# A change to a kernel

A Trainium2 kernel in raw Bass. Each change is traced through the code before it is run; then its result is given, and at the end why.

## The inputs

From the reference program:

~~~python
kernel_name = 'mk_gnn_ffn_d1_gnn_r16_9cabc9'
~~~

The reference program's inputs, by name, type and shape:

~~~text
x: float32 [625, 1024]
src: int32 [10625]
dst: int32 [10625]
L0_gnn_W_self0: float32 [1024, 1024]
L0_gnn_W_neigh0: float32 [1024, 1024]
L0_gnn_b0: float32 [1024]
L0_gnn_W_self1: float32 [1024, 1024]
L0_gnn_W_neigh1: float32 [1024, 1024]
L0_gnn_b1: float32 [1024]
L0_ffn_gate_w: float32 [8, 1024]
L0_ffn_experts_gate_up: float32 [8, 2816, 1024]
L0_ffn_experts_down: float32 [8, 1024, 1408]
L0_ffn_shared_gate_w: float32 [176, 1024]
L0_ffn_shared_up_w: float32 [176, 1024]
L0_ffn_shared_down_w: float32 [1024, 176]
L0_ffn_shared_expert_gate_w: float32 [1, 1024]
~~~

## The kernel

This version passes the check below. Parts that the changes do not touch are left out, as marked.

~~~python
import numpy as np
import concourse.bass as bass
from concourse import mybir
from contextlib import ExitStack, contextmanager
F32 = mybir.dt.float32
F32R = mybir.dt.float32r
F16 = mybir.dt.float16
I32 = mybir.dt.int32
ALU = mybir.AluOpType
ACT = mybir.ActivationFunctionType
AX = mybir.AxisListType
N = 625
TP = 125
NT = 5
D = 1024
KC = 8
NE = 8
# ... lines 18 to 20 left out
NB = 5
YROWS = 2 * N + NB * 128
UNIT = 2048
NRAW = 4
NHL = 2
EPS = 1e-5
class Counter:
    def __init__(self, sem, step=1):
        self.sem, self.step, self.n = sem, step, 0
    def now(self):
        return (self.sem, self.n)
class Engine:
    def __init__(self, sem):
        self.main = Counter(sem)
        self.ops = []
        self.top = self.ops
        self.seen = {}
        self.regs = None
    def wait(self, *tokens):
        for sem, n in tokens:
            if n > self.seen.get(id(sem), 0):
                self.seen[id(sem)] = n
                self.ops.append(lambda e, s=sem, v=n: e.wait_ge(s, v))
    def run(self, fn):
        self.ops.append(fn)
    def do(self, fn, counter=None):
        c = counter or self.main
        c.n += c.step
        self.ops.append(lambda e, s=c.sem, k=c.step: fn(e).then_inc(s, k))
        return (c.sem, c.n)
# ... lines 51 to 71 stand in the diff
        go(self.top)
def build(nc, x, src, dst, b0, b1, wn0, ws0, wn1, ws1, gate, sgu, sd, wgu, wd, out):
    ctx = ExitStack()
    with ctx:
# ... lines 76 to 79 left out
        ident = sb("ident", [128, 128], F32)
        iota = sb("iota", [128, 640], F16)
        tri = sb("tri", [128, 128], F16)
        ones16 = sb("ones16", [128, 128], F16)
        zero16 = sb("zero16", [128, 128], F16)
        ones = sb("ones", [128, 128], F32)
        before = sb("before", [128, NE, NE], F32)
# ... lines 87 to 89 left out
        tokid = sb("tokid", [128, NT], F16)
# ... lines 91 to 116 left out
        posm = sb("posm", [128, NT, NE], F32)
# ... lines 118 to 129 left out
        idx = sb("idx", [128, NE * NB], I32)
        raw = [sb(f"raw{i}", [128, UNIT], F32) for i in range(NRAW)]
        wh = [sb(f"wh{i}", [128, UNIT], F32R) for i in range(NHL)]
        wl = [sb(f"wl{i}", [128, UNIT], F32R) for i in range(NHL)]
        base = (nc.sbuf_base + 31) // 32 * 32
        def at(name, shape, dt, offset):
            return nc.alloc_sbuf_tensor_at(name, shape, dt, offset=base + offset)
        R1, R2, RA, XR, RX = 0, 40960, 81920, 107520, 128000
# ... lines 138 to 141 left out
        x1 = at("x1", [128, NT, D], F32, R2)
        h1 = at("h1", [128, NT, D], F32, R2 + 20480)
# ... lines 144 to 151 left out
        a32 = at("a32", [128, NT, 640], F32, XR)
        dinv = at("dinv", [128, 640], F32, XR + 12800)
        srci = at("srci", [128, EC], I32, XR + 16384)
        dsti = at("dsti", [128, EC], I32, XR + 16736)
        xres = at("xres", [128, NT, D], F32, XR)
        ohs = [at(f"ohs{i}", [128, 640], F16, RX + 2560 * i) for i in range(3)]
        ohd = [at(f"ohd{i}", [128, 640], F16, RX + 2560 * i + 1280) for i in range(3)]
        r32 = [at(f"r32{i}", [128, 640], F32, RX + 2560 * i) for i in range(2)]
        b1t = at("b1t", [1, D], F32, RX + 5120)
        x2 = [at(f"x2{i}", [128, D], F32, RX + 4096 * i) for i in range(2)]
        hsTh = at("hsTh", [128, 2, 640], F32R, RA)
# ... lines 163 to 180 stand in the diff
        at("end", [128, 8], F32, RX + 9216)
        ps = ctx.enter_context(nc.psum_tensor("ps", [128, 4096], F32))
        def bank(k):
            return ps[:, 512 * k:512 * k + 512]
        x2d = nc.dram_tensor("x2d", [N, D], F32, kind="Internal").ap()
        yd = nc.dram_tensor("yd", [YROWS, D], F32, kind="Internal").ap()
        accd = nc.dram_tensor("accd", [N, D], F32, kind="Internal").ap()
        pe, act, dve, pool, sp = (Engine(sem(f"s_{n}")) for n in ("pe", "act", "dve", "pool", "sp"))
        def dma_counter(name):
            return Counter(sem(name), 16)
        xt_ = "j p h -> p j h"
        x_t = x.rearrange("(j p) h -> p j h", p=TP)
        x2_t = x2d.rearrange("(j p) h -> p j h", p=TP)
        acc_t = accd.rearrange("(j p) h -> p j h", p=TP)
        out_t = out.rearrange("(j p) h -> p j h", p=TP)
        units = []
# ... lines 197 to 203 stand in the diff
            units += [(wgu[e, c], 128, UNIT) for c in range(IC)]
            for half in range(2):
                units += [(wd[e, half, :, 2048 * d:min(2048 * d + 2048, 5632)], 128, min(2048, 5632 - 2048 * d))
                          for d in range(3)]
# ... lines 208 to 213 stand in the diff
                sp.wait(conv_hi[u - NRAW], conv_lo[u - NRAW])
            loaded[u] = sp.do(lambda e: e.dma_start(raw[u % NRAW][0:p, 0:n], ap), raw_dma[u % NRAW])
        def convert(u):
            if u >= len(units):
                return
            assert u == next_conv[0]
# ... lines 220 to 230 stand in the diff
                                                          ALU.subtract))
        next_load = [0]
        def load_ahead(u):
            while next_load[0] <= min(u + NRAW - 1, len(units) - 1):
                if next_load[0] >= NRAW and next_load[0] - NRAW not in conv_lo:
# ... lines 236 to 243 stand in the diff
        t_small = act.do(lambda e: e.dma_start(g32[:, :, :], gate), s_c)
        t_mem = pool.do(lambda e: e.memset(ident[:, :], 0.0))
        pool.do(lambda e: e.memset(ones[:, :], 1.0))
# ... lines 247 to 250 left out
        pool.do(lambda e: e.iota(tokid[:, :], [[TP, NT]], base=0, channel_multiplier=1,
                                 allow_small_or_imprecise_dtypes=True))
        t_mem = pool.do(lambda e: e.iota(iota[:, :], [[1, 640]], base=0, channel_multiplier=0,
                                         allow_small_or_imprecise_dtypes=True))
        pool.wait(t_mem)
        pool.do(lambda e: e.affine_select(out=ident[:, :], in_=ident[:, :], compare_op=ALU.not_equal, fill=1.0,
                                          base=0, pattern=[[-1, 128]], channel_multiplier=1))
        pool.do(lambda e: e.affine_select(out=tri[:, :], in_=tri[:, :], compare_op=ALU.is_gt, fill=0.0,
                                          base=0, pattern=[[1, 128]], channel_multiplier=-1))
# ... lines 260 to 269 stand in the diff
            dve.then(lambda e: e.bn_aggr(mv[0:TP, j, :], st[0:TP, j, :, :]))
            t = dve.do(lambda e: e.tensor_scalar(sd_[0:TP, j:j + 1], mv[0:TP, j, 1:2], EPS, None, ALU.add))
            act.wait(t)
            t = act.do(lambda e: e.activation(sd_[0:TP, j:j + 1], sd_[0:TP, j:j + 1], ACT.Sqrt))
            return t
        def layer_norm_apply(dst_ap, src_ap, j, t):
            dve.wait(t)
            dve.then(lambda e: e.reciprocal(rs[0:TP, j:j + 1], sd_[0:TP, j:j + 1]))
            return dve.do(lambda e: e.tensor_scalar(dst_ap, src_ap, mv[0:TP, j, 0:1], rs[0:TP, j:j + 1],
                                                    ALU.subtract, ALU.mult))
        free = {k: () for k in range(8)}
        def split_from_psum(hi_ap, lo_ap, p_ap, ready, banks):
            act.wait(ready)
            th = act.do(lambda e: e.activation(hi_ap, p_ap, ACT.Copy))
            dve.wait(ready, th)
            tl = dve.do(lambda e: e.tensor_tensor(lo_ap, p_ap, hi_ap.bitcast(F32), ALU.subtract))
            for k in banks:
                free[k] = (th, tl)
            return th, tl
        def turn(src_ap, j, hT, lT):
            for q in range(2):
                k = 6 + q
                pe.wait(*free[k])
                pe.wait(t_const)
                def mm(e, q=q, k=k):
                    for i in range(4):
                        r = e.transpose(bank(k)[:, TP * i:TP * i + TP], src_ap[:, 128 * (4 * q + i):128 * (4 * q + i) + 128],
                                        ident[0:TP, 0:TP])
                    return r
                t = pe.do(mm)
                o = (slice(None), slice(4 * q, 4 * q + 4), slice(TP * j, TP * j + TP))
                last = split_from_psum(hT[o], lT[o], bank(k)[:, 0:500].rearrange("p (a b) -> p a b", a=4), t, [k])
            return last
# ... lines 303 to 314 stand in the diff
            pe.wait(*ready)
            for half in range(2):
                for kq in range(2):
                    u = u0 + 2 * half + kq
                    pe.wait(conv_hi[u], conv_lo[u])
                    for j in range(NT):
                        if kq == 0:
                            pe.wait(*free[j])
                        def mm(e, half=half, kq=kq, j=j, u=u):
                            if bias is not None and kq == 0:
                                e.matmul(bank(j)[0:TP, :], ones[0:1, 0:TP], bias[0:1, 512 * half:512 * half + 512],
                                         start=True, stop=False)
# ... lines 327 to 333 stand in the diff
                                r = e.matmul(bank(j)[0:TP, :], b, wv, start=False, stop=(k == KC - 1))
                            return r
                        t = pe.do(mm)
                        if kq == 1:
                            evac(half, j, t)
                    unit_done[u] = t
                    convert(u + 2)
        z_t = []
        def evac_z(half, j, t):
            z_t.extend(split_from_psum(zh[0:TP, 4 * half:4 * half + 4, j, :], zl[0:TP, 4 * half:4 * half + 4, j, :],
# ... lines 344 to 349 stand in the diff
        for k in range(7):
            pe.wait(*free[k])
        def zero_banks(e):
            for k in range(7):
                r = e.matmul(bank(k), zero16[:, :], iota[:, 0:512], start=True, stop=False, skip_group_check=True)
# ... lines 355 to 357 left out
        for c in range(EC):
            if c >= 3:
                dve.wait(oh_done[c - 3])
            dve.do(lambda e, c=c: e.tensor_scalar(ohs[c % 3][0:TP, 0:626], iota[0:TP, 0:626], srcf[0:TP, c:c + 1], None,
# ... lines 362 to 365 left out
            def mm(e, c=c):
                for j in range(NT):
                    a = N * j
                    while a < N * (j + 1):
                        z = min(N * (j + 1), (a // 512 + 1) * 512)
                        r = e.matmul(ps[0:TP, a:z], ohs[c % 3][0:TP, TP * j:TP * j + TP],
                                     ohd[c % 3][0:TP, a - N * j:z - N * j], start=False, stop=(c == EC - 1),
                                     skip_group_check=True)
                        a = z
                return r
            oh_done[c] = pe.do(mm)
        dve.wait(oh_done[EC - 1], t_zero)
# ... lines 378 to 402 left out
        t_xr = act.do(lambda e: e.dma_start(xres[0:TP, :, :], x_t), dma_counter("s_xr"))
# ... lines 404 to 406 left out
        for o in range(KC):
# ... lines 408 to 411 left out
            pe.wait(*free[ka], *free[ka + 1], *z_t, t_ath, t_atl)
            def mm(e, o=o, u=u, ka=ka):
                cut = [(0, 512), (512, 626)]
# ... lines 415 to 421 stand in the diff
                                         stop=False)
                return r
            t_w = pe.do(mm)
            def mm2(e, o=o, ka=ka):
                cut = [(0, 512), (512, 626)]
                dst_ap = ps[:, 512 * ka:512 * ka + 626]
                for s in range(NT):
                    a_, b_ = zh[0:TP, o, s, :], zl[0:TP, o, s, :]
                    for n, (lhs, rhs) in enumerate(((a_, ath), (a_, atl), (b_, ath))):
# ... lines 431 to 438 left out
            p_ap = ps[:, 512 * ka:512 * ka + 626]
            act.wait(t)
            th = act.do(lambda e, o=o, p_ap=p_ap: e.activation(yTh[:, o, 0:626], p_ap, ACT.Relu, bias=b0t[:, o:o + 1]))
            dve.wait(t, th)
            dve.then(lambda e, o=o, p_ap=p_ap: e.tensor_scalar(r32[o % 2][:, 0:626], p_ap, b0t[:, o:o + 1], 0.0, ALU.add,
                                                               ALU.max))
            tl = dve.do(lambda e, o=o: e.tensor_tensor(yTl[:, o, 0:626], r32[o % 2][:, 0:626],
# ... lines 446 to 468 left out
        x2_sent, x2_turned, x2T_t = {}, {}, {}
        pe.wait(*z2_t)
        def neighbours(j):
            for half in range(2):
                k = (2 * j + half) % 4
                pe.wait(*free[k])
                def mm(e, half=half, k=k):
                    for s in range(NT):
                        a_, b_ = ath[0:TP, s, TP * j:TP * j + TP], atl[0:TP, s, TP * j:TP * j + TP]
                        c = slice(512 * half, 512 * half + 512)
                        for n, (lhs, rhs) in enumerate(((a_, z2h), (a_, z2l), (b_, z2h))):
                            r = e.matmul(bank(k)[0:TP, :], lhs, rhs[0:TP, s, c], start=(s == 0 and n == 0),
                                         stop=(s == NT - 1 and n == 2))
                    return r
                t = pe.do(mm)
                c = slice(512 * half, 512 * half + 512)
                dve.wait(t, res_t[half, j])
# ... lines 486 to 507 left out
        pe.wait(t_gh, t_gl, *free[5])
        for j in range(NT):
            pe.wait(*x2T_t[j])
            def mm(e, j=j):
                o = bank(5)[0:TP, 10 * j:10 * j + 10]
                for k in range(KC):
                    a_, b_ = (w[:, k, TP * j:TP * j + TP] for w in (x2Th, x2Tl))
                    e.matmul(o, a_, gl[:, k, :], start=(k == 0), stop=False)
                    e.matmul(o, b_, gh[:, k, :], start=False, stop=False)
                    r = e.matmul(o, a_, gh[:, k, :], start=False, stop=(k == KC - 1))
                return r
            t_lg = pe.do(mm)
        pe.wait(conv_hi[U_SH], conv_lo[U_SH])
        for j in range(NT):
            pe.wait(*free[j])
        sh_t = {}
        for kq in range(2):
            u = U_SH + kq
            pe.wait(conv_hi[u], conv_lo[u])
            for j in range(NT):
                def mm(e, kq=kq, j=j, u=u):
                    o = bank(j)[0:TP, 0:352]
# ... lines 530 to 536 stand in the diff
                    return r
                sh_t[j] = pe.do(mm)
            unit_done[u] = sh_t[NT - 1]
            if kq == 0:
                convert(U_SH + 2)
        V = slice(0, TP)
        dve.wait(t_lg)
        dve.then(lambda e: e.tensor_copy(lg[V, :, :], bank(5)[V, 0:50].rearrange("p (j f) -> p j f", j=NT)))
        free[5] = (dve.main.now(),)
        t_lgs = dve.main.now()
# ... lines 547 to 551 left out
        act.wait(dve.main.now())
# ... lines 553 to 570 left out
        pe.wait(t_sel, *free[6])
# ... lines 572 to 588 left out
        free[6] = (dve.main.now(),)
        dve.then(lambda e: e.scalar_tensor_tensor(out=posm[V], in0=pos[V], scalar=1.0, in1=sel[V], op0=ALU.add,
                                                  op1=ALU.mult))
# ... lines 592 to 601 stand in the diff
            def mm(e):
# ... lines 603 to 609 stand in the diff
            dve.wait(p_done[x_])
            c = slice(NB * x_, NB * x_ + NB)
            idx_t[x_] = dve.do(lambda e: e.tensor_copy(idx[:, c], bank(5)[:, c]))
            free[5] = (idx_t[x_],)
        slots(0)
        hs_t = {}
        for j in range(NT):
# ... lines 617 to 620 left out
            dve.wait(t)
            hs_t[j] = dve.do(lambda e, j=j: e.tensor_tensor(hs[V, j, :], sg[j % 2][V, :], bank(j)[V, 176:352], ALU.mult))
# ... lines 623 to 639 stand in the diff
        u = U_SH + 2
        pe.wait(conv_hi[u], conv_lo[u])
        s_acc = dma_counter("s_acc")
        for j in range(NT):
            pe.wait(*hsT_t[j])
            for half in range(2):
                k = (2 * j + half) % 5
# ... lines 647 to 655 stand in the diff
                    return r
                t = pe.do(mm)
                dve.wait(t)
                c_ = slice(512 * half, 512 * half + 512)
                t2 = dve.do(lambda e, j=j, k=k, c_=c_: e.scalar_tensor_tensor(
# ... lines 661 to 669 stand in the diff
        dve.do(lambda e: e.tensor_tensor(rows[V], pos[V], start[V, :].unsqueeze(1).to_broadcast([TP, NT, NE]), ALU.add))
        dve.then(lambda e: e.tensor_tensor(gt[V], sel[V, :, :].unsqueeze(2).to_broadcast(S4), below, ALU.mult))
# ... lines 672 to 674 left out
        dve.then(lambda e: e.tensor_tensor(lo_[V], sel[V], hi_[V], ALU.subtract))
# ... lines 676 to 680 left out
        t_rows = dve.do(lambda e: e.tensor_copy(ihi[V, :], rhi[V, :]))
        def load_counts(eng):
            eng.wait(t_ne)
            def fn(e):
                eng.regs = [e.value_load(ne[0:1, i:i + 1], min_val=0, max_val=N) for i in range(NE)]
# ... lines 686 to 691 left out
        def counters(eng, name, step=1):
            return [eng.main if eng and b == 0 else Counter(sem(f"s_{name}{b}"), step) for b in range(NB)]
# ... lines 694 to 701 stand in the diff
                self.cs = cs
                for b in range(1, NB):
                    eng.wait(cs[b].now())
                    eng.run(lambda e, b=b: self.emit(e, eng, x_, b))
            def end(self):
                self.total = [c.n - n for c, n in zip(self.cs, self.n)]
            def emit(self, e, eng, x_, b):
                with e.If(eng.regs[x_] < 128 * b + 1):
                    if self.cs[b].step == 16:
                        e.inc_swdge_sem([self.cs[b].sem], [self.total[b]], mode="add")
                    else:
# ... lines 713 to 775 stand in the diff
            tT[c, b] = t
        def keep_h(x_, c, b):
            t = tT[c, b]
            act.wait(t)
            th = act.do(lambda e: e.activation(eTh[:, b, c, :], bank(7)[:, 0:128], ACT.Copy), c_act[b])
            dve.wait(t, th)
            tl = dve.do(lambda e: e.tensor_tensor(eTl[:, b, c, :], bank(7)[:, 0:128], eTh[:, b, c, :].bitcast(F32),
                                                  ALU.subtract), c_dve[b])
# ... lines 784 to 797 stand in the diff
                        k = main_bank(b, par)
                        kb = (b, par) if b == 0 else (b, 0)
                        pe.wait(*bfree[kb])
                        if c == 0:
                            pe.wait(*XT_t[x_, b, 0], *XT_t[x_, b, 1])
# ... lines 803 to 809 stand in the diff
                            return r
                        t = pe.do(mm, c_pe[b])
                        if b == 0:
                            unit_done[u] = t
# ... lines 814 to 818 left out
                        ts_ = act.do(lambda e, b=b, k=k: e.activation(sl[b][:, :], bank(k)[:, 0:128], ACT.Silu), c_act[b])
# ... lines 820 to 822 left out
                        mul_t[x_, c, b] = dve.do(lambda e, b=b, k=k: e.tensor_tensor(
                            he[b][:, :], sl[b][:, :], bank(k)[:, 128:256], ALU.mult), c_dve[b])
# ... lines 825 to 861 stand in the diff
                        kb = (b, half) if b == 0 else (b, 0)
                        with pe.when(x_, b), act.when(x_, b), pool.when(x_, b):
                            if d == 0:
# ... lines 865 to 871 stand in the diff
                                return r
                            t = pe.do(mm, c_pe[b])
# ... lines 874 to 899 stand in the diff
            s_hi = dma_counter(f"s_hi{j}")
            t = pool.do(lambda e, j=j: e.indirect_dma_start(
                out=yhi[V, j, :], out_offset=None, in_=yd[0:2 * N, :],
                in_offset=bass.IndirectOffsetOnAxis(ap=ihi[V, j:j + 1], axis=0)), s_hi)
# ... lines 904 to 906 left out
            sp.wait(t)
            t_out = sp.do(lambda e, j=j: e.dma_start(out_t[:, j, :], acc[V, j, :]), s_out)
        sp.wait(t_out)
        assert next_load[0] == len(units) and next_conv[0] == len(units)
# ... lines 911 to 916 left out
def kernel(x, src, dst, L0_gnn_W_self0, L0_gnn_W_neigh0, L0_gnn_b0, L0_gnn_W_self1, L0_gnn_W_neigh1, L0_gnn_b1,
           L0_ffn_gate_w, L0_ffn_experts_gate_up, L0_ffn_experts_down, L0_ffn_shared_gate_w, L0_ffn_shared_up_w,
           L0_ffn_shared_down_w, L0_ffn_shared_expert_gate_w):
    import concourse.bacc as bacc
    from concourse.bass_utils import run_bass_kernel_spmd
    A = np.ascontiguousarray
    def halves(w):
        return A(np.asarray(w).reshape(2, 4, 128, 2, 512).transpose(3, 0, 2, 1, 4)).reshape(2, 2, 128, 2048)
    def columns(w):
        return A(np.asarray(w).reshape(8, 128, 4, 2, 128).transpose(2, 1, 3, 0, 4)).reshape(4, 128, 2048)
    gates = np.concatenate([np.asarray(L0_ffn_gate_w), np.asarray(L0_ffn_shared_expert_gate_w),
                            np.zeros((1, D), np.float32)], 0)
# ... lines 929 to 935 stand in the diff
    dn = A(dn.transpose(0, 1, 4, 3, 2)).reshape(NE, 2, 128, IC * 512)
    arrays = {
        "x": A(np.asarray(x)),
        "src": A(np.asarray(src).reshape(EC, TP).T),
        "dst": A(np.asarray(dst).reshape(EC, TP).T),
        "b0": A(np.asarray(L0_gnn_b0).reshape(8, 128).T),
        "b1": A(np.asarray(L0_gnn_b1).reshape(1, D)),
# ... lines 943 to 946 left out
        "gate": gates, "sgu": sgu, "sd": sdn, "wgu": gu, "wd": dn,
# ... lines 948 to 955 left out
~~~

## The check

Each version is built for the chip and then run in the instruction-level simulator with its race detector on. The run must end, and the outputs must be finite and agree with the reference within bounds. A version can fail by a data race, a semaphore race, a deadlock, NaN or inf, wrong values, a read of memory that it has not written, or a refusal by the build. The simulator fills memory that was never written with NaN and refuses most reads of bytes that still belong to an earlier tile.

## Change 1, to the kernel above

~~~diff
--- before.py
+++ after.py
@@ -51,21 +51,25 @@
     def then(self, fn):
         self.wait(self.do(fn))
     @contextmanager
+    def branch(self, cond):
+        outer, seen = self.ops, dict(self.seen)
+        self.ops = []
+        yield
+        outer.append((cond, self.ops))
+        self.ops, self.seen = outer, seen
+    @contextmanager
     def when(self, x, b):
         if b == 0:
             yield
-            return
-        outer, seen = self.ops, dict(self.seen)
-        self.ops = []
-        yield
-        outer.append((x, b, self.ops))
-        self.ops, self.seen = outer, seen
+        else:
+            with self.branch(lambda: self.regs[x] > 128 * b):
+                yield
     def replay(self, e):
         def go(ops):
             for op in ops:
                 if isinstance(op, tuple):
-                    x, b, body = op
-                    with e.If(self.regs[x] > 128 * b):
+                    cond, body = op
+                    with e.If(cond()):
                         go(body)
                 else:
                     op(e)
@@ -163,18 +167,19 @@
         hsTl = at("hsTl", [128, 2, 640], F32R, RA + 5120)
         hs = at("hs", [128, NT, 176], F32, RA + 10240)
         sg = [at(f"sg{i}", [128, 176], F32, RA + 13760 + 704 * i) for i in range(2)]
-        Pm = [at(f"Pm{i}", [128, NT, 640], F16, R1 + 6400 * i) for i in range(2)]
+        Pm = [at(f"Pm{i}", [128, NT, 640], F16, R1 + 15360 + 6400 * i) for i in range(3)]
         gt = at("gt", [128, NT, NE, NE], F32, R1 + 12800)
         eq = at("eq", [128, NT, NE, NE], F32, R1 + 14080)
         XTh = at("XTh", [128, NB, KC, 128], F32R, R1)
         XTl = at("XTl", [128, NB, KC, 128], F32R, R1 + 20480)
         eTh = at("eTh", [128, NB, IC, 128], F32R, R2)
         eTl = at("eTl", [128, NB, IC, 128], F32R, R2 + 28160)
-        XGO = [97280, 101376, RX, RX + 4096]
-        Xg = [at(f"Xg{i}", [128, D], F32, XGO[i]) for i in range(4)]
-        yst = [at(f"yst{i}", [128, 512], F32, XR + 2048 * i) for i in range(6)]
-        sl = [at(f"sl{i}", [128, 128], F32, XR + 12288 + 512 * i) for i in range(6)]
-        he = [at(f"he{i}", [128, 128], F32, XR + 15360 + 512 * i) for i in range(6)]
+        Xg = [at(f"Xg{i}", [128, D], F32, 97280 + 4096 * i) for i in range(2)]
+        yst = [at(f"yst{i}", [128, 512], F32, 105472 + 2048 * i) for i in range(3)]
+        sl = [at(f"sl{i}", [128, 128], F32, 111616 + 512 * i) for i in range(NB)]
+        he = [at(f"he{i}", [128, 128], F32, 114176 + 512 * i) for i in range(NB)]
+        wh.append(at("wh2", [128, UNIT], F32R, 117760))
+        wl.append(at("wl2", [128, UNIT], F32R, 125952))
         acc = at("acc", [128, NT, D], F32, R1)
         ylo = at("ylo", [128, NT, D], F32, R1 + 20480)
         yhi = at("yhi", [128, NT, D], F32, R2)
@@ -197,7 +202,7 @@
         for w in (wn0, ws0, wn1, ws1):
             for q in range(4):
                 units.append((w[q // 2, q % 2] if len(w.shape) == 4 else w[q], 128, UNIT))
-        units += [(sgu[0], 128, 1408), (sgu[1], 128, 1408), (sd, 88, UNIT)]
+        units += [(sgu[0], 128, 1408), (sgu[1], 128, 1408), (sd, 128, UNIT)]
         U_SH = 16
         U_FF = 19
         for e in range(NE):
@@ -208,6 +213,13 @@
         raw_dma = [dma_counter(f"s_raw{i}") for i in range(NRAW)]
         loaded, conv_hi, conv_lo, unit_done = {}, {}, {}, {}
         next_conv = [0]
+        t_accd = []
+        def slot(u):
+            return u % 2 if u < U_FF else (u - U_FF + 1) % 3
+        def lay_there(u):
+            if u < U_FF:
+                return u - 2
+            return u - 3 if u >= U_FF + 3 else (U_FF - 2, -1, U_FF - 1)[u - U_FF]
         def load(u):
             ap, p, n = units[u]
             if u >= NRAW:
@@ -220,11 +232,15 @@
             next_conv[0] += 1
             load_ahead(u)
             _, p, n = units[u]
-            r, h, l = raw[u % NRAW], wh[u % NHL], wl[u % NHL]
+            r, h, l = raw[u % NRAW], wh[slot(u)], wl[slot(u)]
             act.wait(loaded[u])
-            if u >= NHL:
-                act.wait(unit_done[u - NHL])
-                dve.wait(unit_done[u - NHL])
+            last = lay_there(u)
+            if last >= 0:
+                act.wait(unit_done[last])
+                dve.wait(unit_done[last])
+            if u == U_FF + 1:
+                act.wait(*t_accd)
+                dve.wait(*t_accd)
             conv_hi[u] = act.do(lambda e: e.activation(h[0:p, 0:n], r[0:p, 0:n], ACT.Copy))
             dve.wait(loaded[u], conv_hi[u])
             conv_lo[u] = dve.do(lambda e: e.tensor_tensor(l[0:p, 0:n], r[0:p, 0:n], h[0:p, 0:n].bitcast(F32),
@@ -236,8 +252,9 @@
                     break
                 load(next_load[0])
                 next_load[0] += 1
-        s_x, s_i, s_c, s_z = (dma_counter(n) for n in ("s_x", "s_i", "s_c", "s_z"))
-        t_x = [sp.do(lambda e: e.dma_start(x1[0:TP, :, :], x_t), s_x)]
+        s_i, s_c, s_z = (dma_counter(n) for n in ("s_i", "s_c", "s_z"))
+        t_x = [sp.do(lambda e, j=j: e.dma_start(x1[0:TP, j, :], x_t[:, j, :]), dma_counter(f"s_x{j}in"))
+               for j in range(NT)]
         t_edges = act.do(lambda e: e.dma_start(srci[0:TP, :], src), s_i)
         t_edges = act.do(lambda e: e.dma_start(dsti[0:TP, :], dst), s_i)
         t_small = act.do(lambda e: e.dma_start(b0t[:, :], b0), s_c)
@@ -260,10 +277,6 @@
         t_const = pool.do(lambda e: e.affine_select(out=before[:, :, :], in_=before[:, :, :], compare_op=ALU.is_gt,
                                                     fill=0.0, base=0, pattern=[[1, NE], [-1, NE]],
                                                     channel_multiplier=0))
-        zt = pool.do(lambda e: e.memset(xres[:, 0, :], 0.0))
-        pool.wait(zt)
-        for i in range(10):
-            t_zero = pool.do(lambda e, i=i: e.dma_start(yd[128 * i:128 * i + 128, :], xres[:, 0, :]), s_z)
         def layer_norm_stats(src_ap, j):
             dve.do(lambda e: e.bn_stats(st[0:TP, j, 0, :], src_ap[:, 0:512]))
             dve.then(lambda e: e.bn_stats(st[0:TP, j, 1, :], src_ap[:, 512:1024]))
@@ -303,12 +316,17 @@
         load_ahead(0)
         t_pad = pool.do(lambda e: e.memset(hTh[:, :, 625:640].bitcast(F32), 0.0))
         t_pad = pool.do(lambda e: e.memset(hTl[:, :, 625:640].bitcast(F32), 0.0))
-        dve.wait(*t_x)
-        ts = [layer_norm_stats(x1[0:TP, j, :], j) for j in range(NT)]
-        th_ = [layer_norm_apply(h1[0:TP, j, :], x1[0:TP, j, :], j, ts[j]) for j in range(NT)]
-        convert(0)
+        ts, th_ = [], []
+        for j in range(NT):
+            dve.wait(t_x[j])
+            ts.append(layer_norm_stats(x1[0:TP, j, :], j))
+            if j:
+                th_.append(layer_norm_apply(h1[0:TP, j - 1, :], x1[0:TP, j - 1, :], j - 1, ts[j - 1]))
+        th_.append(layer_norm_apply(h1[0:TP, NT - 1, :], x1[0:TP, NT - 1, :], NT - 1, ts[NT - 1]))
         for j in range(NT):
             pe.wait(th_[j])
+            if j == 3:
+                convert(0)
             t_hT = turn(h1[0:TP, j, :], j, hTh, hTl)
         convert(1)
         def tokens_by_weights(u0, hT, lT, ready, evac, bias=None):
@@ -327,7 +345,7 @@
                             for i in range(4):
                                 k = 4 * kq + i
                                 a, b = hT[:, k, TP * j:TP * j + TP], lT[:, k, TP * j:TP * j + TP]
-                                wv, wlv = (w[u % NHL][:, 512 * i:512 * i + 512] for w in (wh, wl))
+                                wv, wlv = (w[slot(u)][:, 512 * i:512 * i + 512] for w in (wh, wl))
                                 first = k == 0 and bias is None
                                 e.matmul(bank(j)[0:TP, :], a, wlv, start=first, stop=False)
                                 e.matmul(bank(j)[0:TP, :], a, wv, start=False, stop=False)
@@ -344,6 +362,9 @@
                                        bank(j)[0:TP, :].rearrange("p (a b) -> p a b", a=4), t, [j]))
         pe.wait(t_pad)
         tokens_by_weights(0, hTh, hTl, t_hT, evac_z)
+        pool.wait(pool.do(lambda e: e.memset(xres[:, 0, :], 0.0)), unit_done[0])
+        for i in range(10):
+            t_zero = pool.do(lambda e, i=i: e.dma_start(yd[128 * i:128 * i + 128, :], xres[:, 0, :]), s_z)
         dve.wait(t_edges, t_const)
         dve.do(lambda e: e.tensor_copy(srcf[0:TP, :], srci[0:TP, :]))
         dve.then(lambda e: e.tensor_copy(dstf[0:TP, :], dsti[0:TP, :]))
@@ -415,7 +436,7 @@
                 dst_ap = ps[:, 512 * ka:512 * ka + 626]
                 for k in range(KC):
                     w0 = 1024 * (o % 2) + 128 * k
-                    wv, wlv = (w[u % NHL][:, w0:w0 + 128] for w in (wh, wl))
+                    wv, wlv = (w[slot(u)][:, w0:w0 + 128] for w in (wh, wl))
                     for lhs, rhs in ((wv, hTh), (wv, hTl), (wlv, hTh)):
                         for a, z in cut:
                             r = e.matmul(dst_ap[:, a:z], lhs, rhs[:, k, a:z], start=(k == 0 and lhs is wv and rhs is hTh),
@@ -530,7 +551,7 @@
                     for i in range(4):
                         k = 4 * kq + i
                         a_, b_ = (w[:, k, TP * j:TP * j + TP] for w in (x2Th, x2Tl))
-                        wv, wlv = (w[u % NHL][:, 352 * i:352 * i + 352] for w in (wh, wl))
+                        wv, wlv = (w[slot(u)][:, 352 * i:352 * i + 352] for w in (wh, wl))
                         e.matmul(o, a_, wlv, start=(k == 0), stop=False)
                         e.matmul(o, a_, wv, start=False, stop=False)
                         r = e.matmul(o, b_, wv, start=False, stop=(k == KC - 1))
@@ -592,10 +613,10 @@
         dve.then(lambda e: e.tensor_scalar(posm[V], posm[V], -1.0, None, ALU.add))
         p_done, idx_t = {}, {}
         def slots(x_):
-            if x_ >= 2:
-                dve.wait(p_done[x_ - 2])
+            if x_ >= 3:
+                dve.wait(p_done[x_ - 3])
             for j in range(NT):
-                t = dve.do(lambda e, j=j: e.tensor_scalar(Pm[x_ % 2][V, j, :], iota[V, :], posm[V, j, x_:x_ + 1], None,
+                t = dve.do(lambda e, j=j: e.tensor_scalar(Pm[x_ % 3][V, j, :], iota[V, :], posm[V, j, x_:x_ + 1], None,
                                                           ALU.is_equal))
             pe.wait(t)
             pe.wait(*free[5])
@@ -603,7 +624,7 @@
                 for b in range(NB):
                     o = bank(5)[:, NB * x_ + b:NB * x_ + b + 1]
                     for j in range(NT):
-                        r = e.matmul(o, Pm[x_ % 2][V, j, 128 * b:128 * b + 128], tokid[V, j:j + 1], start=(j == 0),
+                        r = e.matmul(o, Pm[x_ % 3][V, j, 128 * b:128 * b + 128], tokid[V, j:j + 1], start=(j == 0),
                                      stop=(j == NT - 1))
                 return r
             p_done[x_] = pe.do(mm)
@@ -623,17 +644,25 @@
             free[j] = (hs_t[j],)
         convert(U_SH + 3)
         hsT_t = []
+        pool.wait(*x2T_t[NT - 1])
+        pool.do(lambda e: e.memset(hsTh[:, 1, :].bitcast(F32), 0.0))
+        t_hs0 = pool.do(lambda e: e.memset(hsTl[:, 1, :].bitcast(F32), 0.0))
+        act.wait(t_hs0)
+        dve.wait(t_hs0)
         for j in range(NT):
             k = 6 + j % 2
             pe.wait(hs_t[j], *free[k])
             def mm(e, j=j, k=k):
                 for c in range(2):
-                    r = e.transpose(bank(k)[0:88, TP * c:TP * c + TP], hs[V, j, 88 * c:88 * c + 88], ident[0:TP, 0:TP])
+                    r = e.transpose(bank(k)[0:128 - 80 * c, TP * c:TP * c + TP], hs[V, j, 128 * c:min(128 * c + 128, 176)], ident[0:TP, 0:TP])
                 return r
             t = pe.do(mm)
-            o = (slice(0, 88), slice(None), slice(TP * j, TP * j + TP))
-            hsT_t.append(split_from_psum(hsTh[o], hsTl[o], bank(k)[0:88, 0:250].rearrange("p (c t) -> p c t", c=2), t,
-                                         [k]))
+            parts = []
+            for c, rows_ in ((0, slice(0, 128)), (1, slice(0, 48))):
+                o = (rows_, c, slice(TP * j, TP * j + TP))
+                parts += split_from_psum(hsTh[o], hsTl[o], bank(k)[rows_, TP * c:TP * c + TP], t, [k])
+            free[k] = tuple(parts)
+            hsT_t.append(parts)
         dve.wait(t_eg)
         dve.then(lambda e: e.tensor_scalar(eg[V, :], eg[V, :], 1.0, None, ALU.add))
         dve.then(lambda e: e.reciprocal(sw[V, :], eg[V, :]))
@@ -647,9 +676,9 @@
                 pe.wait(*free[k])
                 def mm(e, j=j, half=half, k=k, u=u):
                     for c in range(2):
-                        a_, b_ = (w[0:88, c, TP * j:TP * j + TP] for w in (hsTh, hsTl))
+                        a_, b_ = (w[:, c, TP * j:TP * j + TP] for w in (hsTh, hsTl))
                         w0 = 1024 * c + 512 * half
-                        wv, wlv = (w[u % NHL][0:88, w0:w0 + 512] for w in (wh, wl))
+                        wv, wlv = (w[slot(u)][:, w0:w0 + 512] for w in (wh, wl))
                         e.matmul(bank(k)[V, :], a_, wlv, start=(c == 0), stop=False)
                         e.matmul(bank(k)[V, :], a_, wv, start=False, stop=False)
                         r = e.matmul(bank(k)[V, :], b_, wv, start=False, stop=(c == 1))
@@ -661,9 +690,10 @@
                     out=xres[V, j, c_], in0=bank(k)[V, :], scalar=sw[V, j:j + 1], in1=xres[V, j, c_], op0=ALU.mult,
                     op1=ALU.add))
                 free[k] = (t2,)
+            slots(j + 1)
         unit_done[u] = t
         t_shared = t2
-        for x_ in range(1, NE):
+        for x_ in range(NT + 1, NE):
             slots(x_)
         t_idx = idx_t[NE - 1]
         dve.do(lambda e: e.tensor_tensor(wt[V], sc[V], sel[V], ALU.mult))
@@ -694,8 +724,7 @@
         c_pe, c_act, c_dve = counters(pe, "peb"), counters(act, "actb"), counters(dve, "dveb")
         x_pe, x_act, x_dve = counters(pe, "pex"), counters(act, "actx"), counters(dve, "dvex")
         gat = counters(None, "gat", 16)
-        ywr = counters(None, "ywr", 16)
-        ywr_second = dma_counter("s_ywr0b")
+        ywr = [counters(None, f"ywr{h}", 16) for h in range(2)]
         class Skips:
             def __init__(self, x_, eng, cs):
                 self.n = [c.n for c in cs]
@@ -713,63 +742,64 @@
                         e.sem_inc(self.cs[b].sem, self.total[b])
         gather_t, turned_t, XT_t = {}, {}, {}
         pool.wait(*[x2_sent[j] for j in range(NT)])
-        def gather(x_):
-            sk = Skips(x_, pool, gat)
+        def take_tokens(x_):
+            sk = [Skips(x_, pool, gat), Skips(x_, pe, x_pe), Skips(x_, act, x_act), Skips(x_, dve, x_dve)]
             pool.wait(idx_t[x_])
+            for b in range(2):
+                gather(x_, b)
             for b in range(NB):
-                with pool.when(x_, b):
-                    s = b % 4
-                    if x_ == 0 and b == 4:
-                        pass
-                    for key in [(x_, b - 4), (x_ - 1, s), (x_ - 1, s + 4)]:
-                        if key in turned_t:
-                            pool.wait(turned_t[key])
-                    gather_t[x_, b] = pool.do(lambda e, b=b, s=s: e.indirect_dma_start(
-                        out=Xg[s][:, :], out_offset=None, in_=x2d[:, :],
-                        in_offset=bass.IndirectOffsetOnAxis(ap=idx[:, NB * x_ + b:NB * x_ + b + 1], axis=0)), gat[b])
-            sk.end()
-        def turn_tokens(x_):
-            sk = [Skips(x_, pe, x_pe), Skips(x_, act, x_act), Skips(x_, dve, x_dve)]
-            for b in range(NB):
-                with pe.when(x_, b), act.when(x_, b), dve.when(x_, b):
-                    pe.wait(gather_t[x_, b])
-                    for q in range(2):
-                        k = 6 + q
-                        pe.wait(*free[k])
-                        def mm(e, b=b, q=q, k=k):
-                            for i in range(4):
-                                r = e.transpose(bank(k)[:, 128 * i:128 * i + 128],
-                                                Xg[b % 4][:, 128 * (4 * q + i):128 * (4 * q + i) + 128], ident[:, :])
-                            return r
-                        t = pe.do(mm, x_pe[b])
-                        p_ap = bank(k).rearrange("p (a t) -> p a t", a=4)
-                        ho, lo = XTh[:, b, 4 * q:4 * q + 4, :], XTl[:, b, 4 * q:4 * q + 4, :]
-                        act.wait(t)
-                        th = act.do(lambda e, ho=ho, p_ap=p_ap: e.activation(ho, p_ap, ACT.Copy), x_act[b])
-                        dve.wait(t, th)
-                        tl = dve.do(lambda e, ho=ho, lo=lo, p_ap=p_ap: e.tensor_tensor(lo, p_ap, ho.bitcast(F32),
-                                                                                       ALU.subtract), x_dve[b])
-                        XT_t[x_, b, q] = (th, tl)
-                        free[k] = free[k] + (th, tl)
-                    turned_t[x_, b] = t
+                turn_tokens(x_, b)
+                if b + 2 < NB:
+                    gather(x_, b + 2)
             for s in sk:
                 s.end()
+        def gather(x_, b):
+            with pool.when(x_, b):
+                for key in [(x_, b - 2)] if b >= 2 else [(x_ - 1, i) for i in range(b, NB, 2)]:
+                    if key in turned_t:
+                        pool.wait(turned_t[key])
+                gather_t[x_, b] = pool.do(lambda e: e.indirect_dma_start(
+                    out=Xg[b % 2][:, :], out_offset=None, in_=x2d[:, :],
+                    in_offset=bass.IndirectOffsetOnAxis(ap=idx[:, NB * x_ + b:NB * x_ + b + 1], axis=0)), gat[b])
+        def turn_tokens(x_, b):
+            with pe.when(x_, b), act.when(x_, b), dve.when(x_, b):
+                pe.wait(gather_t[x_, b])
+                for q in range(2):
+                    k = 6 + q
+                    pe.wait(*free[k])
+                    def mm(e, q=q, k=k):
+                        for i in range(4):
+                            r = e.transpose(bank(k)[:, 128 * i:128 * i + 128],
+                                            Xg[b % 2][:, 128 * (4 * q + i):128 * (4 * q + i) + 128], ident[:, :])
+                        return r
+                    t = pe.do(mm, x_pe[b])
+                    p_ap = bank(k).rearrange("p (a t) -> p a t", a=4)
+                    ho, lo = XTh[:, b, 4 * q:4 * q + 4, :], XTl[:, b, 4 * q:4 * q + 4, :]
+                    act.wait(t)
+                    th = act.do(lambda e, ho=ho, p_ap=p_ap: e.activation(ho, p_ap, ACT.Copy), x_act[b])
+                    dve.wait(t, th)
+                    tl = dve.do(lambda e, ho=ho, lo=lo, p_ap=p_ap: e.tensor_tensor(lo, p_ap, ho.bitcast(F32),
+                                                                                   ALU.subtract), x_dve[b])
+                    XT_t[x_, b, q] = (th, tl)
+                    free[k] = free[k] + (th, tl)
+                turned_t[x_, b] = t
         def main_bank(b, half):
             return half if b == 0 else b + 1
         small = {}
         bfree = {(b, h): () for b in range(NB) for h in range(2)}
         y_t, y_sent, mul_t, gu_t, tT, eT_t, silu_t = {}, {}, {}, {}, {}, {}, {}
-        yst_free = {b: [] for b in range(6)}
+        yst_free = {i: () for i in range(3)}
+        take_tokens(0)
         pool.wait(t_shared)
-        t_accd = None
-        gather(0)
-        t_accd = pool.do(lambda e: e.dma_start(acc_t, xres[V, :, :]), s_acc)
-        turn_tokens(0)
+        t_accd.append(pool.do(lambda e: e.dma_start(acc_t, xres[V, :, :]), s_acc))
+        convert(U_FF + 1)
         for b in range(NB):
             for h in range(2):
                 k = main_bank(b, h)
                 bfree[b, h] = free[k]
-        act.wait(t_accd)
+        act.wait(*t_accd)
+        def rows_written():
+            return [c.now() for cs in ywr for c in cs]
         def turn_h(x_, c, b):
             pe.wait(mul_t[x_, c, b], *[t for v in small.values() for t in v])
             t = pe.do(lambda e: e.transpose(bank(7)[:, 0:128], he[b][:, :], ident[:, :]), c_pe[b])
@@ -784,14 +814,14 @@
             small[b] = (th, tl)
             eT_t[x_, b] = (th, tl)
         for x_ in range(NE):
-            sk = [Skips(x_, pe, c_pe), Skips(x_, act, c_act), Skips(x_, dve, c_dve), Skips(x_, pool, ywr)]
+            sk = [Skips(x_, pe, c_pe), Skips(x_, act, c_act), Skips(x_, dve, c_dve), Skips(x_, pool, ywr[0]),
+                  Skips(x_, pool, ywr[1])]
             u0 = U_FF + 17 * x_
             small["tokens"] = tuple(free[7])
             for c in range(IC):
                 u = u0 + c
                 pe.wait(conv_hi[u], conv_lo[u])
-                if next_conv[0] == u + 1:
-                    convert(u + 1)
+                convert(u + 2)
                 for b in range(NB - 1, -1, -1):
                     with pe.when(x_, b), act.when(x_, b), dve.when(x_, b):
                         par = c % 2
@@ -803,7 +833,7 @@
                         def mm(e, b=b, k=k, u=u):
                             o = bank(k)[:, 0:256]
                             for i in range(KC):
-                                wv, wlv = (w[u % NHL][:, 256 * i:256 * i + 256] for w in (wh, wl))
+                                wv, wlv = (w[slot(u)][:, 256 * i:256 * i + 256] for w in (wh, wl))
                                 e.matmul(o, XTh[:, b, i, :], wlv, start=(i == 0), stop=False)
                                 e.matmul(o, XTh[:, b, i, :], wv, start=False, stop=False)
                                 r = e.matmul(o, XTl[:, b, i, :], wv, start=False, stop=(i == KC - 1))
@@ -825,37 +855,29 @@
                         bfree[kb] = (mul_t[x_, c, b],)
                         if c:
                             keep_h(x_, c - 1, b)
-                if next_conv[0] == u + 1:
-                    convert(u + 1)
             for b in range(NB - 1, -1, -1):
                 with pe.when(x_, b), act.when(x_, b), dve.when(x_, b):
                     turn_h(x_, IC - 1, b)
                     keep_h(x_, IC - 1, b)
             if x_ + 1 < NE:
                 free[7] = tuple(t for v in small.values() for t in v)
-                gather(x_ + 1)
-                turn_tokens(x_ + 1)
+                take_tokens(x_ + 1)
             else:
                 t_gu_end = pe.main.now()
-                pool.wait(t_gu_end, t_accd, t_rows)
+                pool.wait(t_gu_end, *t_accd, t_rows)
                 t_acc = pool.do(lambda e: e.dma_start(acc[V, :, :], acc_t), dma_counter("s_acc2"))
-                for b in range(NB):
-                    pool.wait(ywr[b].now())
-                pool.wait(ywr_second.now())
+                pool.wait(*rows_written())
                 s_lo = dma_counter("s_lo")
                 for j in range(NT):
                     t_lo = pool.do(lambda e, j=j: e.indirect_dma_start(
                         out=ylo[V, j, :], out_offset=None, in_=yd[0:2 * N, :],
                         in_offset=bass.IndirectOffsetOnAxis(ap=ilo[V, j:j + 1], axis=0)), s_lo)
-            for b in range(NB):
-                pool.wait(ywr[b].now())
-            pool.wait(ywr_second.now(), t_zero)
+            pool.wait(*rows_written(), t_zero)
             for half in range(2):
                 for d in range(3):
                     u = u0 + IC + 3 * half + d
                     pe.wait(conv_hi[u], conv_lo[u])
-                    if next_conv[0] == u + 1:
-                        convert(u + 1)
+                    convert(u + 2)
                     chunks = range(4 * d, min(4 * d + 4, IC))
                     for b in range(NB - 1, -1, -1):
                         k = main_bank(b, half)
@@ -865,7 +887,7 @@
                                 pe.wait(*bfree[kb], *eT_t[x_, b])
                             def mm(e, b=b, k=k, u=u, d=d, chunks=chunks):
                                 for i, c in enumerate(chunks):
-                                    wv, wlv = (w[u % NHL][:, 512 * i:512 * i + 512] for w in (wh, wl))
+                                    wv, wlv = (w[slot(u)][:, 512 * i:512 * i + 512] for w in (wh, wl))
                                     e.matmul(bank(k), eTh[:, b, c, :], wlv, start=(c == 0), stop=False)
                                     e.matmul(bank(k), eTh[:, b, c, :], wv, start=False, stop=False)
                                     r = e.matmul(bank(k), eTl[:, b, c, :], wv, start=False, stop=(c == IC - 1))
@@ -874,26 +896,22 @@
                             if b == 0:
                                 unit_done[u] = t
                             if d == 2:
-                                s = 5 if (b == 0 and half) else b
+                                s = (b + half) % 3
                                 act.wait(t, *yst_free[s])
                                 ty = act.do(lambda e, s=s, k=k: e.activation(yst[s][:, :], bank(k), ACT.Copy), c_act[b])
                                 bfree[kb] = (ty,)
                                 pool.wait(ty)
                                 tw = pool.do(lambda e, s=s, b=b, x_=x_, half=half: e.dma_start(
                                     yd[bass.ds(first_row[x_] + 128 * b, 128), 512 * half:512 * half + 512],
-                                    yst[s][:, :]), ywr_second if b == 0 and half else ywr[b])
-                                yst_free[s] = [tw]
-                    if next_conv[0] == u + 1:
-                        convert(u + 1)
+                                    yst[s][:, :]), ywr[half][b])
+                                yst_free[s] += (tw,)
             for s in sk:
                 s.end()
         dve.wait(t_acc, t_lo)
         for j in range(NT):
             dve.then(lambda e, j=j: e.scalar_tensor_tensor(out=acc[V, j, :], in0=ylo[V, j, :], scalar=wlo[V, j:j + 1],
                                                            in1=acc[V, j, :], op0=ALU.mult, op1=ALU.add))
-        for b in range(NB):
-            pool.wait(ywr[b].now())
-        pool.wait(ywr_second.now())
+        pool.wait(*rows_written())
         pool.wait(pe.main.now())
         s_out = dma_counter("s_out")
         for j in range(NT):
@@ -929,7 +947,8 @@
     gates = A(gates.reshape(10, 8, 128).transpose(2, 1, 0))
     sgu = np.concatenate([np.asarray(L0_ffn_shared_gate_w), np.asarray(L0_ffn_shared_up_w)], 0)
     sgu = A(sgu.reshape(352, 2, 4, 128).transpose(1, 3, 2, 0)).reshape(2, 128, 1408)
-    sdn = A(np.asarray(L0_ffn_shared_down_w).reshape(D, 2, 88).transpose(2, 1, 0)).reshape(88, 2048)
+    sdn = np.concatenate([np.asarray(L0_ffn_shared_down_w).T, np.zeros((80, D), np.float32)], 0)
+    sdn = A(sdn.reshape(2, 128, D).transpose(1, 0, 2)).reshape(128, 2048)
     gu = np.asarray(L0_ffn_experts_gate_up).reshape(NE, 2, IC, 128, KC, 128)
     gu = A(gu.transpose(0, 2, 5, 4, 1, 3)).reshape(NE, IC, 128, 2048)
     dn = np.asarray(L0_ffn_experts_down).reshape(NE, 2, 512, IC, 128)
~~~

### Trace

1. The diff in order.
- `Engine.branch` is factored out of `when`, with the same condition `regs[x] > 128 * b`.
- Layout: three `Pm`, two `Xg`, three `yst`, five `sl` and `he`, new `wh2` and `wl2`.
- Unit `sd` grows from 88 to 128 partitions.
- `slot`, `lay_there` and the list `t_accd` are new; `convert` uses them.
- `x1` loads as five DMAs on `s_x0in` to `s_x4in`.
- The zeroing of `yd` moves behind the first `tokens_by_weights`.
- The layer norm is interleaved per `j`; `convert(0)` is issued at `j == 3`.
- `u % NHL` becomes `slot(u)` in six matmul bodies.
- `slots` rotates over three `Pm`; calls 1 to 5 move into the shared-down loop.
- `hsT` is cut 128 + 48, with two pool memsets and two `split_from_psum` calls per bank 6 or 7.
- `ywr` becomes two sets of five semaphores.
- `take_tokens` interleaves gathers and transposes; `take_tokens(0)` precedes `pool.wait(t_shared)`.
- The expert loop calls `convert(u + 2)`; `yst` slot is `(b + half) % 3`.
- The host pads `sdn` with 80 zero rows.

2. Offsets. `eTl` ends at 69120 + 28160 = 97280. `Xg` takes 97280 to 105472, `yst` to 111616, `sl` to 114176, `he` to 116736, `wh2` 117760 to 125952, `wl2` to 134144. All are disjoint and below `end` at 137216. `Pm` takes 15360 to 34560 and starts where `eq` ends (14080 + 1280).

3. Loads and layer norm. `dve.wait(t_x[j])` precedes the stats of tile j, and each DMA has its own semaphore. The apply for `j - 1` waits on `ts[j - 1]`, and `st`, `mv`, `sd_`, `rs` are indexed by j. `convert(0)` has `lay_there(0) = -2` and needs `loaded[0]`, which `load_ahead(0)` created.

4. Zeroing of `yd`. The memset covers XR to XR + 4096; `srci` starts at XR + 16384. The DMAs follow `pool.wait` on the memset's own token. `a32` overlays those bytes, and `dve.wait(oh_done[EC - 1], t_zero)` remains, with `t_zero` assigned earlier in the trace. Its count of 160 needs all ten DMAs.

5. Weight slots. Unit 17 has slot 1, unit 18 slot 0. Unit 19 has slot 1 and waits on unit 17. Unit 20 has slot 2 and no predecessor. Unit 21 has slot 0 and waits on unit 18. Unit 22 has slot 1 and waits on 19. Unit 154 has slot 136 % 3 = 1 and waits on 151, also slot 1. `convert(u + 2)` needs `unit_done[u - 1]`, set by `b == 0`, the last block issued; the Trainium skill, "PSUM — Partial Sum Buffer", states that matmuls complete in program order. The call sequence is 19, 20, then 21 at `c == 0`, up to 154, so both asserts hold.

6. Does unit 20 overwrite live data? `wh2` and `wl2` overlay `xres` (107520 to 128000) and `x2`. `act.wait(*t_accd)` and `dve.wait(*t_accd)` run at `u == U_FF + 1`, after the `append`. The pool issues that DMA behind `pool.wait(x2_sent...)` and `pool.wait(t_shared)`, so the readers of both buffers are done. The same waits cover `yst[1]`, `yst[2]`, `sl` and `he`.

7. `Pm` and `slots`. `slots(3)` rewrites `Pm[0]` behind `p_done[0]`; `slots(7)` rewrites `Pm[1]` behind `p_done[4]`. Bank 5 is outside the down banks `(2j + half) % 5`, and `pe.wait(*free[5])` guards it. `XTh` and `XTl` overlay `Pm`; their first writers wait on `x_pe[0]`, the PE main counter, at a count past `p_done[7]`. The earlier tenants of R1 are in lines left out.

8. Shapes of `hsT`. For c = 0, input `hs[V, j, 0:128]` gives 128 × 125 in columns 0:125. For c = 1, `hs[V, j, 128:176]` gives 48 × 125 in columns 125:250. Rows 48 to 127 of `hsTh[:, 1, :]` and `hsTl[:, 1, :]` come from the memsets, and ACT and DVE wait on `t_hs0`, the token of the second of these memsets. The padded weight rows are zero, so the product is unchanged. The memsets wait on `x2T_t[NT - 1]`; the earlier tenants of RA are left out.

9. Are the two splits of one bank ordered against each other? Take j = 0, bank 6, PE token `t`. ACT stream: `act.wait(t)`, A0 reads partitions 0:128, columns 0:125; the second `act.wait(ready)` is dropped as already seen; A1 reads partitions 0:48, columns 125:250. DVE stream: `dve.wait(ready, th)` with A0's token, D0 reads partitions 0:128, columns 0:125; then a wait on A1; D1 reads the second part. A1 waits on nothing from DVE, and D0 waits only on A0. Both are released by the end of A0 and both read bank 6 in quadrants 0 and 1. `free[k] = tuple(parts)` holds back only PE. The Trainium skill, "PSUM — Partial Sum Buffer", states that two engines on one bank and quadrant collide, a ScalarE read against a VectorE read included, even on disjoint columns, and advises guarding by bank and quadrant rather than address. The old code had one ACT read, then one DVE read behind `th`. The new pair is an unordered bank conflict, repeated for all five j.

10. Gathers. `gather(x, 2)` reuses `Xg[0]` behind `turned_t[x, 0]`, `gather(x, 3)` reuses `Xg[1]` behind `turned_t[x, 1]`, `gather(x, 4)` waits on `turned_t[x, 2]`; a running block implies that the lower blocks ran. `gather(x, 1)` waits on (x−1, 1) and (x−1, 3). When these were skipped, the substitute increment follows `eng.wait(cs[b].now())`, so older readers are covered. Without `t_shared`, the first gathers still follow `x2_sent` and `idx_t[0]`; `sg` ends at 97088, below `Xg`.

11. `yst` and `ywr`. Half 0 uses slots 1, 0, 2, 1, 0 for b = 4 to 0; half 1 uses 2, 1, 0, 2, 1. `yst_free[s] += (tw,)` keeps every earlier store, and `act.wait(t, *yst_free[s])` waits on all of them; skipped ones are filled by `Skips(x_, pool, ywr[0])` and `ywr[1]`. Each semaphore carries one DMA per expert, and `pool.wait(*rows_written(), t_zero)` separates experts. Every wait names an earlier token, so no cycle forms. Eight more semaphores are a small addition against the 256 on the core, of which some are reserved.

12. Weighing. Steps 3 to 8, 10 and 11 close, apart from overlays in unseen lines. Step 9 leaves an unordered pair on every schedule, met in the shared expert before the expert loop. The bytes differ and both accesses are reads, so the run would pass if the detector compared addresses only; the Trainium skill does not say how the simulator treats this pair. The hardware rule makes it a bank conflict, and the forecast is a race report on bank 6 at j = 0.

Verdict before the run: it fails with a data race (chance of passing: 36 in 100).

### Result

The version failed with a data race.

~~~text
PsumBankConflict: PSUM bank conflict (core 0): DVE READ(ps) and the earlier Activation READ(ps) both use PSUM bank 6, partitions 0-31, and nothing orders them: the earlier instruction is Activation instruction #95 and engine DVE is only synchronized with Activation instructions through #94.
Prior Instruction I-793 : ACT Activation out=[dt.float32r@hsTh_79_set+640:[[1280, 48], [1, 125]]] in=[dt.float32@ps_set+3197:[[4096, 48], [1, 125]], 0, 1, 0] func=ActivationFunctionType.Copy  update:S[s_act]++1
Current Instruction I-7597 : DVE TensorTensor wait:S[s_act]>=88 out=[dt.float32r@hsTl_80_set:[[1280, 128], [1, 125]]] in=[dt.float32@ps_set+3072:[[4096, 128], [1, 125]], dt.float32@hsTh_79_set:[[1280, 128], [1, 125]]] op=AluOpType.subtract  update:S[s_dve]++1
~~~

## Trying a fix

Step 9 found this: I-793 is its A1 (offset 3197 = 3072 + 125, 48 partitions) and I-7597 its D0 (offset 3072, 128 partitions), in bank 6. `s_act` at 88 covers only A0. The second ACT read has to wait for the first DVE read.

~~~diff
--- before.py
+++ after.py
@@ -660,4 +660,5 @@
             parts = []
             for c, rows_ in ((0, slice(0, 128)), (1, slice(0, 48))):
+                act.wait(*parts)
                 o = (rows_, c, slice(TP * j, TP * j + TP))
                 parts += split_from_psum(hsTh[o], hsTl[o], bank(k)[rows_, TP * c:TP * c + TP], t, [k])
~~~

At `c == 0` the list is empty. At `c == 1` ACT waits for A0 and D0, so A0, D0, A1 and D1 form a chain in banks 6 and 7 for every j. D0 needs only A0, so no cycle forms, and no count or space changes. The remaining risk is a later fault hidden by this one, chiefly in the new overlays or the skipped expert blocks. Chance of passing: 85 in 100.

The patched version passed the check.

The pass confirms that the fault is gone and that no second one shows in the simulator; the patched version was not run on a chip. It cures the fault. ACT now waits for D0 between its two copies. Issuing both copies before both subtracts would order the bank too, with one handoff. "D0 needs only A0" leaves out PE token `t`, and "covers only A0" means of the two copies: 88 also counts earlier ACT operations.

## Why change 1 failed

The rule comes from the Trainium skill, "PSUM — Partial Sum Buffer": two engines may not use one bank and quadrant at once, even as readers of disjoint columns. Before the change, one call per bank kept its single DVE read behind its single ACT read through `th`. A chip would be harmed too when the reads overlap: that page reports a collision error and wrong data for colliding readers (not run on a chip).

The trace in hindsight. Step 9 decided it, and it holds. The doubt of step 12, whether the detector compares addresses only, is settled by the message: it tracks bank and partition group, reads against reads included. Steps 7 and 8 left the earlier tenants of R1 and RA to left-out lines, and steps 4 and 6 leaned on left-out lines for the writers of `a32` and readers of `x2`. Step 10 names only `sg` below `Xg`; any earlier tenant of the bytes of `Xg` itself also stands in left-out lines. The patched version keeps those lines unchanged and passes, which clears them in the simulator only. The trace named no second fault, and the run shows none.

To carry over. When one evacuation of a PSUM bank by ScalarE and then VectorE is split into two calls on the same bank and quadrant, check that every ScalarE read is ordered against every VectorE read, across the calls as well as inside each. Disjoint columns and read-only access do not make the pair safe. The same holds for any two of TensorE, ScalarE and VectorE on one bank and quadrant, for writes as well as reads.
